# A change to a kernel

A Trainium2 kernel in raw Bass. Each change is traced through the code before it is run; then its result is given, and at the end why.

## The inputs

From the reference program:

~~~python
kernel_name = 'mk_gnn_preln_d2_gnn_r8_4c0f3e'
~~~

The reference program's inputs, by name, type and shape:

~~~text
x: float32 [12500, 160]
src: int32 [212500]
dst: int32 [212500]
edge_attr_16: float32 [212500, 16]
edge_attr_3: float32 [212500, 3]
edge_attr_4: float32 [212500, 4]
edge_attr_64: float32 [212500, 64]
node_vec1: float32 [12500, 1]
L0_gnn_Wfc1: float32 [16, 64]
L0_gnn_Wfc2: float32 [64, 192]
L0_gnn_Wsc0: float32 [64, 64]
L0_gnn_Wsc1: float32 [32, 32]
L0_gnn_Wl1_0: float32 [64, 64]
L0_gnn_Wl1_1: float32 [32, 32]
L0_gnn_Wl2_s: float32 [96, 64]
L0_gnn_Wl2_v: float32 [96, 32]
L0_gnn_Wa: float32 [96, 1]
L1_gnn_W_skip0: float32 [64, 96]
L1_gnn_W_skip1: float32 [32, 32]
L1_gnn_W_nl0: float32 [64, 64]
L1_gnn_W_nl1: float32 [32, 32]
L1_gnn_W_fc1: float32 [64, 64]
L1_gnn_W_fc2: float32 [64, 224]
L1_gnn_W_out_s: float32 [96, 96]
L1_gnn_W_out_v: float32 [128, 32]
~~~

## The kernel

This version passes the check below. Parts that the changes do not touch are left out, as marked.

~~~python
from contextlib import ExitStack
import numpy as np
import concourse.bass as bass
from concourse import mybir
F32 = mybir.dt.float32
BF16 = mybir.dt.bfloat16
I32 = mybir.dt.int32
ALU = mybir.AluOpType
ACT = mybir.ActivationFunctionType
AX = mybir.AxisListType
P = 128
N_NODES = 12500
# ... lines 13 to 17 left out
CHUNK_TILES = 8
# ... lines 19 to 21 left out
NCOL = NCHUNK * CHUNK_TILES
HALF = CHUNK_TILES // 2
# ... lines 24 to 27 left out
NBIN = 100
ST_TILES = 2
# ... lines 30 to 32 left out
SLOTS = 4
TURN = 12
PER_TURN = 2
# ... lines 36 to 45 left out
NCHUNK0 = NTURN * PER_TURN
# ... lines 47 to 55 left out
assert PER_TURN % 2 == 0 and MID % 2 == 0 and NBLK + BLOCK_LAG <= MID_STEPS + 2 and NCHUNK % SLOTS == 0
assert NHI * NLO >= NBIN and NCOL % PIECE == 0
# ... lines 58 to 60 left out
SQRT3 = 3.0 ** 0.5
DENOM = 32.0
LN_EPS = 1e-5
class Layer:
    pass
L0 = Layer()
L0.n = 0
L0.fc_in, L0.wnum, L0.nsh, L0.meta = 16, 192, 3, 6
L0.w_cols = ((128, 160), (0, 64), (64, 128), (160, 192))
L0.w_scale = ((0, 160, 64.0 ** -0.5), (160, 192, 64.0 ** -0.5 / SQRT3))
L0.skip_cols = (64, 96)
L0.agg = 449
L0.pw = 452
# ... lines 74 to 80 stand in the diff
L1.fc_in, L1.wnum, L1.nsh, L1.meta = 64, 224, 3, 5
L1.w_cols = ((0, 224),)
L1.w_scale = ((0, 64, 1 / DENOM), (64, 128, SQRT3 / DENOM), (128, 192, 1 / DENOM), (192, 224, SQRT3 * 2.0 ** -0.5 / DENOM))
L1.skip_cols = (96, 96)
L1.agg = 640
L1.pw = 448
L1.pieces_at = 0
L1.hot0 = (288, 160)
L1.hots = [(("p", 0), 2, ("4", 1), 3, ("p", 1), 4, ("3", 0), 5, ("4", 2), 6),
           (("4", 0), 0, ("p", 0), 2, ("p", 1), 4, ("4", 2), 6, ("3", 1), 8),
           (("4", 0), 0, ("3", 2), 1, ("p", 0), 2, ("4", 1), 3, ("p", 1), 4)]
L1.out_cols = 192
L1.kchunks = [128] * 5
L1.hot_bufs, L1.prod_bufs, L1.res_bufs, L1.add_lag = 4, 3, 3, 4
L1.accs, L1.stores, L1.store_lag = 12, 4, STORE_LAG
# ... lines 96 to 110 left out
def build(nc, t, out):
    est = ExitStack()
    g = Shared()
    with est:
        def sb(name, shape, dt, ctx=est):
            return ctx.enter_context(nc.sbuf_tensor(name, shape, dt))
        def sem(name, ctx=est):
            return ctx.enter_context(nc.semaphore(name))
        def dram(name, shape, dt):
            return nc.dram_tensor(name, shape, dt, kind="Internal").ap()
        g.ps = [est.enter_context(nc.psum_tensor(f"bank{i}", [P, 512], F32)) for i in range(2)]
        g.ps2 = [est.enter_context(nc.psum_tensor(f"pair{i}", [P, 2, 512], F32)) for i in range(3)]
# ... lines 123 to 129 left out
        g.iota_n = sb("iota_n", [P, P], F32)
        g.ones_f = sb("ones_f", [P, P], F32)
        g.lower_bf = sb("lower_bf", [P, P], BF16)
        g.upper_bf = sb("upper_bf", [P, P], BF16)
        g.iota_bin = sb("iota_bin", [P, NBIN], BF16)
# ... lines 135 to 148 left out
        g.base_node = sb("base_node", [P, NST], F32)
        g.same_block = sb("same_block", [P, NST], F32)
        g.count_c = [sb(f"count_c{n}", [NHI * NLO, 1], F32) for n in range(2)]
        g.bin_start = [sb(f"bin_start{n}", [1, NBIN], F32) for n in range(2)]
        g.hi1 = sb("hi1", [P, NCOL + CHUNK_TILES], BF16)
# ... lines 154 to 208 left out
            placed.append((g.wn_v[l.n][m:V0:3, V0 + 32 * m:V0 + 32 * m + 32], t[skip]))
    fc = []
    for l, name1, name2 in ((L0, "L0_gnn_Wfc1", "L0_gnn_Wfc2"), (L1, "L1_gnn_W_fc1", "L1_gnn_W_fc2")):
        for h in range(2):
            fc.append((g.w1[l.n][h * l.fc_in:(h + 1) * l.fc_in, 64 * h:64 * h + 64], t[name1]))
            col = 0
            for a, b in l.w_cols:
                fc.append((g.w2[l.n][64 * h:64 * h + 64, col:col + b - a], t[name2][:, a:b]))
                col += b - a
    plain = [(g.wn_s[0][:, 0:S0], t["L0_gnn_Wl1_0"]), (g.wn_s[0][:, S0:], t["L0_gnn_Wsc0"]),
             (g.wn_s[1][:, L1.skip_cols[0]:], t["L1_gnn_W_nl0"]), (g.wn_s[1][:, 0:L1.skip_cols[0]], t["L1_gnn_W_skip0"])]
    return fc, plain, placed
def wide(a, n, w):
# ... lines 222 to 230 stand in the diff
    r.red = sb("bin_red", [P, CHUNK_TILES], F32)
    r.same = sb("same", [P, group * CHUNK_TILES, CHUNK_TILES], BF16)
    r.below = sb("below", [P, group * CHUNK_TILES, CHUNK_TILES], BF16)
    r.inpart = sb("inpart", [P, group * CHUNK_TILES], F32)
    r.rank_f = [sb(f"rank_f{s}", [P, CHUNK_TILES], F32) for s in range(2)]
    r.hot_made, r.hot_ready, r.rank_ready, r.prod_ready, r.summed, r.ranked, r.same_ready, r.place_here = (
        sem(x) for x in ("bin_hot_made", "bin_hot_ready", "rank_ready", "bin_prod_ready", "summed", "ranked", "same_ready",
                         "place_here"))
    return r
def bin_hot(nc, dve, r, g, c, s, free):
    bin_one_hot(dve, r, g, c, s, free)
    bin_count(nc, dve, r, c, s, free)
# ... lines 243 to 249 stand in the diff
    if free is not None:
        dve.wait_ge(r.summed, free)
    dve.wait_ge(r.hot_made, c + 1)
    with nc.allow_low_precision(reason="counts up to eight are whole in bf16"):
        dve.tensor_reduce(r.count[s][:, :], r.hot[s][:, :, :].rearrange("p k b -> p b k"), AX.X,
                          ALU.add).then_inc(r.hot_ready, 1)
def rank_products(dve, r, c, s, again):
    dve.wait_ge(r.rank_ready, c + 1)
    if again:
        dve.wait_ge(r.ranked, c * 2 - 1)
    dve.tensor_tensor(r.prod[:, :, :], r.hot[s][:, :, :],
                      r.bank[:, 0:NBIN].rearrange("p (o b) -> p o b", o=1).to_broadcast([P, CHUNK_TILES, NBIN]),
                      ALU.mult).then_inc(r.prod_ready, 1)
def rank_reduce(dve, r, c, again):
    dve.wait_ge(r.prod_ready, c + 1)
# ... lines 265 to 267 left out
def rank_add(dve, r, c, s, free):
    if free is not None:
        dve.wait_ge(r.place_here, free)
    q = s % r.group
# ... lines 272 to 274 left out
def same_in_partition(dve, r, c):
    cols = lambda a: a.rearrange("p (c k) -> p c k", c=r.group)
    group = r.hi[:, bass.ds((c + r.c0) * CHUNK_TILES, r.group * CHUNK_TILES)]
    dve.tensor_tensor(
        r.same[:, :, :].rearrange("p (c k) j -> p c k j", c=r.group),
        cols(group).rearrange("p c (k o) -> p c k o", o=1).to_broadcast([P, r.group, CHUNK_TILES, CHUNK_TILES]),
        cols(group).rearrange("p c (o j) -> p c o j", o=1).to_broadcast([P, r.group, CHUNK_TILES, CHUNK_TILES]),
        ALU.is_equal).then_inc(r.same_ready, 1)
def below_in_partition(dve, r, g, it):
    dve.wait_ge(r.same_ready, it * 3 + 1)
    dve.tensor_tensor(
        r.below[:, :, :].rearrange("p (c k) j -> p c (k j)", c=r.group),
        r.same[:, :, :].rearrange("p (c k) j -> p c (k j)", c=r.group),
        g.tri[:, :, :].rearrange("p (o k) j -> p o (k j)", o=1).to_broadcast([P, r.group, CHUNK_TILES * CHUNK_TILES]),
        ALU.mult).then_inc(r.same_ready, 1)
def count_in_partition(dve, r, it, again):
    dve.wait_ge(r.same_ready, it * 3 + 2)
    if again:
# ... lines 293 to 301 stand in the diff
    x = Shared()
    x.l = l
    if scratch is None:
        scratch = sb("table_scratch", [P, 6 * NST], F32)[:, :]
    x.iota_u, x.done, x.blk, x.part, x.part2, x.part3 = (scratch[:, n * NST:(n + 1) * NST] for n in range(6))
    x.up = sb("up", [NBLK, 1], I32)
    x.tiles_i = sb("tiles_i", [NBLK, 1], I32)
    x.tiles_c = sb("tiles_c", [NBLK, 1], F32)
    x.ends_c = sb("ends_c", [NBLK, 1], F32)
    x.count_w = sb("count_w", [NBLK, P], F32)
    x.tiles_w = sb("tiles_w", [NBLK, P], F32)
    x.iota_ready, x.tab, x.tab_mm = (sem(n) for n in ("iota_ready", "tab", "tab_mm"))
    return x
def tables_dve(dve, x, g):
# ... lines 316 to 325 left out
    then(dve.tensor_scalar(x.count_w[:, :], g.ones_f[0:NBLK, :], count[0:NBLK, :], None, ALU.mult))
    then(dve.tensor_scalar(x.tiles_w[:, :], g.ones_f[0:NBLK, :], x.tiles_c[:, :], None, ALU.mult))
    dve.wait_ge(x.tab_mm, 1)
    then(dve.tensor_copy(x.ends_c[:, :], g.ps2[0][0:NBLK, 0, 0:1]))
# ... lines 330 to 333 left out
    then(dve.tensor_copy(two(x.blk), g.ps2[0][:, :, 0:HST]))
    then(dve.tensor_scalar(two(x.part), g.ps2[2][:, :, 0:HST], -float(ST), None, ALU.mult))
    then(dve.tensor_tensor(two(x.part2), g.ps2[1][:, :, 0:HST], two(x.part), ALU.add))
# ... lines 337 to 339 left out
    then(dve.tensor_scalar(g.base_node[:, :], x.blk, float(P), None, ALU.mult))
# ... lines 341 to 345 left out
def tables_pe(pe, x, g):
    pe.wait_ge(x.tab, 6)
    pe.matmul(g.ps2[0][0:NBLK, 0, 0:1], g.upto_f[0:NBLK, 0:NBLK], x.tiles_c[:, :], start=True,
              stop=True).then_inc(x.tab_mm, 1)
    pe.wait_ge(x.tab, 8)
    for k, w in enumerate((g.ones_f[0:NBLK, :], x.count_w[:, :], x.tiles_w[:, :])):
        for h in range(2):
            last = pe.matmul(g.ps2[k][:, h, 0:HST], w, x.done[0:NBLK, h * HST:(h + 1) * HST], start=True, stop=True)
    last.then_inc(x.tab_mm, 1)
    pe.wait_ge(x.tab, 11)
def weight_tile(pe, l, g, out, hT, k):
    h = slice(64 * (k // HALF), 64 * (k // HALF) + 64)
    return pe.matmul(out, hT[h, k % HALF * P:(k % HALF + 1) * P], g.w2[l.n][h, :], start=True, stop=True)
def sort_edges(nc, t, g):
    with ExitStack() as ctx:
        def sb(name, shape, dt):
            return ctx.enter_context(nc.sbuf_tensor(f"{name}_e", shape, dt))
        used = []
        def sem(name):
            used.append(nc.alloc_semaphore(f"{name}_e"))
            return used[-1]
# ... lines 367 to 382 left out
        hi0 = sb("hi0", [P, NCOL], BF16)
        hi = [hi0, g.hi1]
# ... lines 385 to 389 left out
        by_lo = sb("by_lo", [NHI * NLO, NLO], F32)
        spread = sb("spread", [NHI * NLO, NHI, NLO], F32)
        place = [sb(f"place{s}", [P, CHUNK_TILES], I32) for s in range(SLOTS)]
        rows = [sb(f"rows{s}", [P, CHUNK_TILES, L0.width], I32) for s in range(SLOTS)]
        meta = [sb(f"meta{s}", [P, CHUNK_TILES, L0.meta], I32) for s in range(2)]
        turned = [sb(f"turned{s}", [2 * L0.fc_in, HALF * P], F32) for s in range(2)]
        hT = [sb(f"hT{s}", [P, HALF * P], F32) for s in range(2)]
        attr = sb("attr", [P, NBLK], F32)
        bn = [sb(f"bn{s}", [P, 6], F32) for s in range(2)]
        mv = [sb(f"mv{s}", [P, 2], F32) for s in range(2)]
        std = [sb(f"std{s}", [P, 1], F32) for s in range(2)]
        rstd = [sb(f"rstd{s}", [P, 1], F32) for s in range(2)]
        scale = [sb(f"scale{s}", [P, 2], F32) for s in range(2)]
# ... lines 403 to 409 stand in the diff
        hid = g.ps[1]
        w_bank = [g.ps2[0][:, 0, :], g.ps2[0][:, 1, :], g.ps2[1][:, 0, :], g.ps2[1][:, 1, :]]
        bins = [g.ps2[n][0:NHI * NLO, 0, 0:CHUNK_TILES * NLO] for n in range(2)]
        small = [g.ps2[n][:, 1, :] for n in range(2)]
        turn_bank, out_bank = g.ps2[2][:, 0, :], g.ps2[2][:, 1, :]
        NPIECE = NCOL // PIECE
        NODE_TURNS = NBLK // 2
        ns, nv = S0 + L0.skip_cols[0], V0 + L0.skip_cols[1]
        block = ctx.enter_context(nc.Block())
        def behind(fn):
            def run_(step, it, s):
                if step is not None and not 0 <= step - 1 < NCHUNK:
                    return
# ... lines 423 to 437 left out
        def _(sp):
# ... lines 439 to 452 left out
            def chunk(step, it, s):
                c = it * SLOTS + s
                if step is None or step < NCHUNK:
# ... lines 456 to 459 left out
                    sp.dma_start(turned[s % 2][:, :],
                                 lanes(t["turned0"][bass.ds(c * 2 * L0.fc_in, 2 * L0.fc_in), :], SMALL_LANES)
                                 ).then_inc(turned_here[s % 2], 16)
                    sp.dma_start(meta[s % 2][:, :, :],
                                 lanes(t["meta0"][bass.ds(c * P, P), :], SMALL_LANES)).then_inc(meta_here[s % 2], 16)
                b = nodes(2)(step, it, s)
                if b is not None:
                    _, b, q, use = b
                    sp.wait_ge(feat_ready, b + 1)
                    sp.dma_start(g.feat_tab[0][bass.ds(b * P, P), :], feat[q][:, :]).then_inc(stored[q], 16)
# ... lines 470 to 473 left out
        def _(pool):
# ... lines 475 to 478 left out
            for m in (g.ones_f, g.lower_bf, g.upper_bf):
# ... lines 480 to 482 left out
            pool.memset(g.hi1[:, NCOL:], 0.0).then_inc(s_zero, 1)
# ... lines 484 to 488 left out
            pool.iota(g.iota_bin[:, :], [[1, NBIN]], base=0, channel_multiplier=0,
# ... lines 490 to 503 left out
            pool.iota(g.iota_n[:, :], [[1, P]], base=0, channel_multiplier=0,
                      allow_small_or_imprecise_dtypes=True).then_inc(s_const, 1)
            pool.wait_ge(piece_hot, 2 * NPIECE)
            pool.iota(x.iota_u, [[1, NST]], base=0, channel_multiplier=0,
                      allow_small_or_imprecise_dtypes=True).then_inc(x.iota_ready, 1)
            def scatter(step, it, s):
# ... lines 510 to 514 left out
                for k in range(CHUNK_TILES):
                    pool.indirect_dma_start(
                        out=g.sorted_rows[0], out_offset=bass.IndirectOffsetOnAxis(ap=place[s][:, k:k + 1], axis=0),
# ... lines 518 to 522 left out
        def _(act):
# ... lines 524 to 543 left out
            def to_place(step, it, s):
                c = it * SLOTS + s
                act.wait_ge(r.ranked, c * 2 + 2)
                act.activation(place[s][:, :], r.rank_f[s % 2][:, :], ACT.Copy).then_inc(r.place_here, 1)
# ... lines 548 to 561 left out
        def _(dve):
            def digits(n):
# ... lines 564 to 567 left out
                for i, (shift, out) in enumerate(((7, hi[n][:, 0:NCOL]), (10, digit_hi), (None, digit_lo))):
# ... lines 569 to 578 left out
            def piece_hots(n):
                for i in range(NPIECE):
# ... lines 581 to 584 left out
                    dve.tensor_tensor(hot_hi[j % 2][:, :, :], wide(g.iota_bin[:, 0:NHI], PIECE, NHI),
                                      tall(digit_hi[:, cols], PIECE, NHI), ALU.is_equal)
                    dve.tensor_tensor(hot_lo[j % 2][:, :, :], wide(g.iota_bin[:, 0:NLO], PIECE, NLO),
                                      tall(digit_lo[:, cols], PIECE, NLO), ALU.is_equal).then_inc(piece_hot, 1)
            def bin_counts(n):
# ... lines 590 to 606 left out
                dve.tensor_copy(g.bin_start[n][:, :], small[n][0:1, 8:8 + NBIN]).then_inc(bin_step, 1)
# ... lines 608 to 612 left out
                              ALU.add).then_inc(masks, 1)
            digits(0)
            piece_hots(0)
            digits(1)
            piece_hots(1)
            dve.wait_ge(masks, 2)
            bin_counts(0)
            bin_counts(1)
            dve.wait_ge(s_fc, 16 * len(fc))
            for l in (L0, L1):
                for a, b, c in l.w_scale:
                    dve.tensor_scalar(g.w2[l.n][:, a:b], g.w2[l.n][:, a:b], c, None, ALU.mult).then_inc(s_scaled, 1)
            dve.wait_ge(s_in, 32)
# ... lines 626 to 631 stand in the diff
                if step is None or step >= SLOTS:
                    dve.wait_ge(rows_sent[s], CHUNK_TILES * 16 * it)
                dve.tensor_copy(rows[s][:, :, L0.sh_at:L0.sh_at + 3].bitcast(F32), meta[s % 2][:, :, 1:4].bitcast(F32))
                dve.tensor_copy(rows[s][:, :, L0.key_at:L0.key_at + 1].bitcast(F32), meta[s % 2][:, :, 4:5])
                dve.tensor_copy(rows[s][:, :, L0.idx_at:L0.idx_at + 1], meta[s % 2][:, :, 5:6]).then_inc(copied, 1)
            def node_stats(st, b, q, use):
                xb = g.x_sb[:, bass.ds(b, 1), :].rearrange("p o d -> p (o d)")
                if st is None or st >= 2:
                    dve.wait_ge(root_ready, b - 1)
                    dve.wait_ge(h_ready, b - 1)
                dve.bn_stats(bn[q][:, :], xb).then_inc(stat, 1)
                dve.wait_ge(stat, b * 2 + 1)
                settle(dve, g.passed)
# ... lines 645 to 649 left out
            def node_move(st, b, q, use):
# ... lines 651 to 662 left out
                dve.tensor_scalar(scale[q][:, :], g.attr_s[:, 0:2, bass.ds(b, 1)].rearrange("p k o -> p (k o)"),
                                  rstd[q][:, :], None, ALU.mult).then_inc(s_scaled, 1)
            def node_finish(st, b, q, use):
# ... lines 666 to 668 left out
                if st is None or st >= 2:
                    dve.wait_ge(stored[q], 16 * use)
                a8, a32 = scale[q][:, 0:1], scale[q][:, 1:2]
                dve.tensor_scalar(feat[q][:, 0:S0], out_bank[:, 0:S0], a8, None, ALU.mult)
                dve.tensor_scalar(feat[q][:, S0:D], out_bank[:, ns:ns + V0], a32, None, ALU.mult)
                xs = g.x_sb[:, bass.ds(b, 1), 0:S0].rearrange("p o d -> p (o d)")
                xv = g.x_sb[:, bass.ds(b, 1), S0:D].rearrange("p o (v m) -> p (o m) v", m=3)
                dve.scalar_tensor_tensor(xs, out_bank[:, S0:ns], a8, xs, ALU.mult, ALU.add)
                dve.scalar_tensor_tensor(xv, out_bank[:, ns + V0:ns + nv].rearrange("p (m v) -> p m v", m=3), a32, xv,
                                         ALU.mult, ALU.add).then_inc(feat_ready, 1)
            def step_(step, it, s):
                c = it * SLOTS + s
                first = step is not None and step < 1
# ... lines 682 to 687 stand in the diff
                b = nodes(0)(step, it, s)
                if b is not None:
                    node_stats(*b)
                if not first:
                    rank_reduce(dve, r, c - 1, step is None or step >= 2)
                if step is None or step < NCHUNK:
                    copy_meta(step, it, s)
                b = nodes(1)(step, it, s)
                if b is not None:
                    node_move(*b)
                if not first:
                    rank_add(dve, r, c - 1, s - 1, c - 2 if step is None or step >= 3 else None)
                b = nodes(2)(step, it, s)
# ... lines 701 to 708 left out
        def _(pe):
# ... lines 710 to 717 left out
                                       start=(i == 0 and q == 0),
                                       stop=(i == NPIECE - 1 and q == PIECE // CHUNK_TILES - 1))
                    mm.then_inc(piece_used, 1)
            def starts(n):
                pe.wait_ge(bin_step, 5 * n + 3)
                pe.matmul(small[n][0:NHI * NLO, 0:1], spread[:, :, :].rearrange("p h l -> p (h l)"),
                          g.ones_f[0:NHI * NLO, 0:1], start=True, stop=True).then_inc(start_mm, 1)
                pe.wait_ge(bin_step, 5 * n + 4)
                pe.matmul(small[n][0:1, 8:8 + NBIN], g.count_c[n][:, :], g.before_f[0:NHI * NLO, 0:NBIN],
                          start=True, stop=True).then_inc(start_mm, 1)
                pe.wait_ge(bin_step, 5 * n + 5)
            piece_sums(0)
            piece_sums(1)
# ... lines 731 to 737 stand in the diff
                pe.wait_ge(turned_here[s % 2], 16 * (it * 2 + s // 2 + 1))
                if step is None or step >= 1:
                    pe.wait_ge(hT_ready, c)
                pe.matmul(hid[:, :], g.w1[0][:, :], turned[s % 2][:, :], start=True, stop=True).then_inc(hid_ready, 1)
            def weights(step, it, s):
                c = it * SLOTS + s
                pe.wait_ge(hT_ready, c + 1)
                for n in (0, 2):
                    if step is None or step >= 1:
                        pe.wait_ge(evicted, c * 4 + n - 2)
                    for k in range(2):
                        for i in PAIRS[n:n + 2]:
                            mm = weight_tile(pe, L0, g, w_bank[i][:, k * L0.wnum:(k + 1) * L0.wnum], hT[s % 2], 2 * i + k)
# ... lines 751 to 767 left out
            def step_(step, it, s):
# ... lines 769 to 772 left out
                if step is None or step < NCHUNK:
                    if step is None or step >= 1:
                        pe.wait_ge(r.prod_ready, c)
                        count_up(pe, r, (s - 1) % 2, g.upper_bf).then_inc(r.summed, 1)
                    pe.wait_ge(r.hot_ready, c + 1)
                    count_up(pe, r, s % 2, g.lower_bf).then_inc(r.rank_ready, 1)
# ... lines 779 to 788 left out
def middle(nc, t, g):
# ... lines 790 to 802 left out
    with ExitStack() as ctx:
        def sb(name, shape, dt):
            return ctx.enter_context(nc.sbuf_tensor(f"{name}_c", shape, dt))
        def sem(name):
            return ctx.enter_context(nc.semaphore(f"{name}_c"))
# ... lines 808 to 819 left out
        turned = [sb(f"turned{h}", [2 * L1.fc_in, HALF * P], F32) for h in range(2)]
        hT = [sb(f"hT{h}", [P, HALF * P], F32) for h in range(2)]
        place = [sb(f"place{h}", [P, CHUNK_TILES], I32) for h in range(2)]
# ... lines 823 to 835 left out
        r = rank_buffers(L1, sb, sem, g, g.ps[0], g.hi1, place, 2, NCHUNK0)
        x = table_buffers(g, L1, sb, sem)
        hid = g.ps[1]
        w_bank = {0: g.ps2[0][:, 0, :], 2: g.ps2[0][:, 1, :], 1: g.ps2[0][:, 0, :], 3: g.ps2[0][:, 1, :]}
        agg_bank, res = g.ps2[1][:, 0, :], g.ps2[1][:, 1, :]
        turn_bank, out_bank = g.ps2[2][:, 0, :], g.ps2[2][:, 1, :]
        block = ctx.enter_context(nc.Block())
        @block.sync
        def _(sp):
            def load_turned(c, h):
                sp.dma_start(turned[h][:, :],
                             lanes(t["turned1"][bass.ds((c + NCHUNK0) * 2 * L1.fc_in, 2 * L1.fc_in), :], WIDE_LANES)
                             ).then_inc(turned_here[h], 16)
            def load_meta(c, h):
                sp.dma_start(meta[h][:, :, :],
                             lanes(t["meta1"][bass.ds((c + NCHUNK0) * P, P), :], SMALL_LANES)).then_inc(meta_here[h], 16)
            def load_agg(step, it, s):
# ... lines 853 to 855 left out
                sp.dma_start(agg[s][:, 0:L0.agg], g.agg_tab[0][bass.ds(b * P, P), :]).then_inc(here[s], 16)
            def store(step, it, s):
                b = it * DEEP + s
                sp.wait_ge(feat_ready, b + 1)
                sp.dma_start(g.feat_tab[1][bass.ds(b * P, P), :],
                             feat[s][:, :, :].rearrange("p h c -> p (h c)")[:, V0:V0 + D]).then_inc(stored[s], 16)
                sp.dma_start(g.skip_tab[bass.ds(b * P, P), :].rearrange("p (h c) -> p h c", h=2),
# ... lines 863 to 889 left out
        def _(pool):
            pool.iota(x.iota_u, [[1, NST]], base=0, channel_multiplier=0,
                      allow_small_or_imprecise_dtypes=True).then_inc(x.iota_ready, 1)
            def send(step, it, s):
# ... lines 894 to 898 left out
                for k in range(CHUNK_TILES):
                    pool.indirect_dma_start(
                        out=g.sorted_rows[1], out_offset=bass.IndirectOffsetOnAxis(ap=place[s][:, k:k + 1], axis=0),
# ... lines 902 to 906 left out
        def _(pe):
# ... lines 908 to 910 left out
            offsets_from_start(pe, r, g)
            hidden(0, 0)
            tables_pe(pe, x, g)
            def counts(step, it, s):
                w = chunk(step, it, s, 0)
                if w is not None:
                    c, h, n, known = w
                    if known >= 1:
                        pe.wait_ge(r.prod_ready, c)
                        count_up(pe, r, 1 - h, g.upper_bf).then_inc(r.summed, 1)
                    pe.wait_ge(r.hot_ready, c + 1)
                    count_up(pe, r, h, g.lower_bf).then_inc(r.rank_ready, 1)
# ... lines 923 to 980 left out
        def _(act):
# ... lines 982 to 997 left out
            def prepare(step, it, s):
# ... lines 999 to 1013 left out
                if w is not None:
                    c, h, n, known = w
                    act.wait_ge(r.ranked, c * 2 + 2)
                    act.activation(place[h][:, :], r.rank_f[h][:, :], ACT.Copy).then_inc(r.place_here, 1)
# ... lines 1018 to 1048 left out
        def _(dve):
# ... lines 1050 to 1089 left out
            def add_conv(step, it, s):
# ... lines 1091 to 1097 left out
                dve.tensor_tensor(c[:, 2:3], c[:, 1:2], g.attr_s[:, 2, bass.ds(b, 1)], ALU.mult).then_inc(chain, 1)
# ... lines 1099 to 1102 left out
                xs = g.x_sb[:, bass.ds(b, 1), 0:S0].rearrange("p o d -> p (o d)")
                xv = g.x_sb[:, bass.ds(b, 1), S0:D].rearrange("p o (v m) -> p (o m) v", m=3)
# ... lines 1105 to 1107 left out
            def node_stats(step, it, s):
                b = it * DEEP + s
                q = s % 2
                xb = g.x_sb[:, bass.ds(b, 1), :].rearrange("p o d -> p (o d)")
# ... lines 1112 to 1136 left out
def messages(nc, t, l, g):
    used = []
    with ExitStack() as ctx:
        def sb(name, shape, dt):
            return ctx.enter_context(nc.sbuf_tensor(f"{name}_m{l.n}", shape, dt))
        def sem(name):
            used.append(nc.alloc_semaphore(f"{name}_m{l.n}"))
            return used[-1]
        sends = l.n == 0
        rows = [sb(f"rows{s}", [P, ST_TILES, l.width], I32) for s in range(HELD)]
        feat = [sb(f"feat{s}", [P, ST_TILES, D], F32) for s in range(RING)]
        hot = [sb(f"hot{s}", [P, ST_TILES, 1 if sends else 4, P], F32) for s in range(l.hot_bufs)]
        prods = l.prod_bufs
        prod = [sb(f"prod{s}", [P, ST_TILES, l.pw], F32) for s in range(prods)]
        acc = [sb(f"acc{s}", [P, l.agg], F32) for s in range(l.accs)]
# ... lines 1152 to 1159 stand in the diff
            scaled, made = outer_ready, inner_ready
            later = [sb(f"later{h}", [P, CHUNK_TILES, L1.width], I32) for h in range(2)]
            meta = [sb(f"meta{h}", [P, CHUNK_TILES, L1.meta], I32) for h in range(2)]
            turned = [sb(f"turned{h}", [2 * L1.fc_in, HALF * P], F32) for h in range(2)]
            hT = [sb(f"hT{h}", [P, HALF * P], F32) for h in range(2)]
            place = [sb(f"place{h}", [P, CHUNK_TILES], I32) for h in range(2)]
            sq = sb("sq", [P, CHUNK_TILES, 3], F32)
            dist = [sb(f"dist{n}", [P, CHUNK_TILES], F32) for n in range(3)]
            turned_here = [sem(f"turned_here{h}") for h in range(2)]
            meta_here = [sem(f"meta_here{h}") for h in range(2)]
# ... lines 1170 to 1182 stand in the diff
                if step is not None and not 0 <= step - lag < NST:
                    return
                q = s - lag
                fn(None if step is None else step - lag, it + q // TURN if q < 0 else it, q % TURN)
            return run_
        def use(it, s, ring):
            return it * (TURN // ring) + s // ring
        def window(step, it, s, part):
            if not sends or s not in WINDOW or WINDOW[s][1] != part or (step is not None and step >= STEPS):
                return None
            j = WINDOW[s][0]
            return it * PER_TURN + j, j % 2, it * (PER_TURN // 2) + j // 2, j if step is not None and it == 0 else 99
        block = ctx.enter_context(nc.Block())
        @block.sync
        def _(sp):
            def group(step, it, s):
# ... lines 1199 to 1201 left out
                if step is None or step >= HELD:
                    sp.wait_ge(acc_ready, u + GROUP - HELD + 1)
                    settle(sp, g.passed)
                _, first = nc.values_load_multi_w_load_instructions(
                    g.first_row[0:1, bass.ds(u, GROUP)], engines=[mybir.EngineType.SP], min_val=0, max_val=E_PAD - ST,
                    skip_runtime_bounds_check_because="the table's rows are cut off there")
                for n in range(GROUP):
                    slot = (s + n) % HELD
                    sp.dma_start(rows[slot][:, :, :],
                                 lanes(g.sorted_rows[l.n][bass.ds(first[n], ST), :].rearrange(
                                     "(p k) w -> p (k w)", k=ST_TILES), WIDE_LANES)).then_inc(rows_here[slot], 16)
            turns(sp, STEPS, TURN, group, upto=NST // TURN)
        @block.gpsimd
        def _(pool):
            def gather(step, it, s):
                u = it * TURN + s
                pool.wait_ge(rows_here[s % HELD], 16 * (use(it, s, HELD) + 1))
                if step is None or step >= RING:
                    pool.wait_ge(prod_ready, u - RING + 1)
                settle(pool, g.passed)
                for k in range(ST_TILES):
                    pool.indirect_dma_start(
                        out=feat[s % RING][:, k, :], out_offset=None, in_=g.feat_tab[l.n],
                        in_offset=bass.IndirectOffsetOnAxis(ap=rows[s % HELD][:, k, l.idx_at:l.idx_at + 1], axis=0)
                    ).then_inc(feat_here[s % RING], 16)
            def send(step, it, s):
# ... lines 1228 to 1232 left out
                h, c = (j - 1) % 2, it * PER_TURN + j - 1
# ... lines 1234 to 1238 left out
                for k in (2 * i, 2 * i + 1):
                    pool.indirect_dma_start(
                        out=g.sorted_rows[1], out_offset=bass.IndirectOffsetOnAxis(ap=place[h][:, k:k + 1], axis=0),
                        in_=later[h][:, k, :], in_offset=None).then_inc(sent[h], 16)
            def step_(step, it, s):
                if step is None or step < NST:
                    gather(step, it, s)
                if sends and (step is None or step >= 6):
                    send(step, it, s)
            turns(pool, STEPS, TURN, step_, tail=6 if sends else 0, upto=NST // TURN)
            if sends:
                for h in range(2):
                    pool.wait_ge(sent[h], CHUNK_TILES * 16 * (NCHUNK0 // 2))
        @block.tensor
        def _(pe):
# ... lines 1254 to 1259 stand in the diff
            def prepare(step, it, s):
                w = window(step, it, s, 0)
                if w is not None:
                    c, h, n, known = w
                    if known >= 1:
                        pe.wait_ge(r.prod_ready, c)
                        count_up(pe, r, 1 - h, g.upper_bf).then_inc(r.summed, 1)
                    pe.wait_ge(r.hot_ready, c + 1)
                    count_up(pe, r, h, g.lower_bf).then_inc(r.rank_ready, 1)
                    pe.wait_ge(hT_ready, c + 1)
                    hidden(1 - h, n + h)
                for part, at in ((1, 1), (2, 4)):
# ... lines 1272 to 1281 left out
            def sums(step, it, s):
                u = it * TURN + s
                out = res[s % l.res_bufs]
                pe.wait_ge(hot_ready, u + 1)
                pe.wait_ge(scaled, u + 1)
                pe.wait_ge(made, u + 1)
                if step is None or step >= l.res_bufs:
                    pe.wait_ge(acc_ready, u - l.res_bufs + 2)
                if sends:
                    for k in range(ST_TILES):
                        mm = pe.matmul(out[:, 0, :], hot[s % l.hot_bufs][:, k, 0, :], prod[s % prods][:, k, 0:l.agg],
                                       start=(k == 0), stop=(k == ST_TILES - 1))
                    mm.then_inc(sum_ready, 1)
# ... lines 1295 to 1297 left out
                for k in range(ST_TILES):
                    for q in range(4):
# ... lines 1300 to 1310 left out
                        bank, col = col // 320, col % 320
                        dst = out[:, bank, col:col + n]
                        if q > 0 and d > 1:
                            dst = dst.rearrange("p (n c) -> p n c", n=per)
                        mm = pe.matmul(dst, hot[s % l.hot_bufs][:, k, q, :], rhs, start=(k == 0 and col == 0),
                                       stop=(k == ST_TILES - 1), skip_group_check=True)
                mm.then_inc(sum_ready, 1)
# ... lines 1318 to 1321 left out
            if sends:
                pe.wait_ge(r.prod_ready, NCHUNK0)
                count_up(pe, r, (NCHUNK0 - 1) % 2, g.upper_bf).then_inc(r.summed, 1)
        @block.scalar
        def _(act):
            def scale_hot(step, it, s):
                u = it * TURN + s
                act.wait_ge(hot_ready, u + 1)
                if step is None or step >= l.hot_bufs:
                    act.wait_ge(sum_ready, u - l.hot_bufs + 1)
                for k in range(ST_TILES):
                    for q in range(3):
                        ins = act.activation(hot[s % l.hot_bufs][:, k, 1 + q, :], hot[s % l.hot_bufs][:, k, 0, :], ACT.Copy,
                                             scale=rows[s % HELD][:, k, l.sh_at + q:l.sh_at + q + 1].bitcast(F32))
                ins.then_inc(hot_scaled, 1)
            def outer(step, it, s):
                u = it * TURN + s
                act.wait_ge(part_ready, u * 2 + 1)
                if step is None or step >= prods:
                    act.wait_ge(sum_ready, u - prods + 1)
# ... lines 1342 to 1347 left out
            def load_turned(c, h):
                act.dma_start(turned[h][:, :],
                              lanes(t["turned1"][bass.ds(c * 2 * L1.fc_in, 2 * L1.fc_in), :], WIDE_LANES)
# ... lines 1351 to 1355 left out
            def load_meta(c, h):
                act.dma_start(meta[h][:, :, :],
                              lanes(t["meta1"][bass.ds(c * P, P), :], SMALL_LANES)).then_inc(meta_here[h], 16)
            def prepare(step, it, s):
# ... lines 1360 to 1370 left out
                for part, at in ((1, 3), (2, 5)):
                    w = window(step, it, s, at)
                    if w is not None:
# ... lines 1374 to 1386 left out
                        if part == 2:
                            act.wait_ge(r.ranked, c * 2 + 2)
                            act.activation(place[h][:, :], r.rank_f[h][:, :], ACT.Copy).then_inc(r.place_here, 1)
            def store(step, it, s):
# ... lines 1391 to 1394 left out
                act.wait_ge(acc_ready, done + 1 if step is None or done < NST else NST + 1)
                settle(act, g.passed)
                _, fields = nc.values_load_multi_w_load_instructions(
                    g.table[0:1, bass.ds(u + STORE_LAG - l.store_lag, l.stores), :].rearrange("p u c -> p (u c)"),
                    engines=[mybir.EngineType.Activation], min_val=0, max_val=SPARE,
                    skip_runtime_bounds_check_because="the table holds block numbers and flags")
                for n in range(l.stores):
# ... lines 1402 to 1406 left out
                    act.dma_start(g.agg_tab[l.n][bass.ds(fields[2 * n] * P, P), :], acc[q][:, :],
# ... lines 1408 to 1413 left out
                prepare(step, it, s)
                store(step, it, s)
            if sends:
                for c in range(2):
                    load_turned(c, c)
                    load_meta(c, c)
                hidden_act(0, 0)
            turns(act, STEPS, TURN, step_, tail=l.store_lag, upto=NST // TURN)
            for s in range(l.accs):
                act.wait_ge(acc_stored[s], 16 * ((NST - s + l.accs - 1) // l.accs))
            if sends:
                for h in range(2):
                    act.wait_ge(turned_here[h], 16 * (NCHUNK0 // 2 + 2 - h))
# ... lines 1427 to 1432 stand in the diff
                bin_hot(nc, dve, r, g, 0, 0, None)
            dve.memset(acc[l.accs - 1][:, :], 0.0).then_inc(acc_ready, 1)
            def prepare(step, it, s):
                w = window(step, it, s, 0)
                if w is not None:
                    c, h, n, known = w
                    dve.wait_ge(meta_here[h], 16 * (n + 1))
                    e3 = meta[h][:, :, 0:3].bitcast(F32)
                    if known >= 1:
                        dve.wait_ge(norm, c * 2)
                    dve.tensor_tensor(sq[:, :, :], e3, e3, ALU.mult).then_inc(norm, 1)
                    if WINDOW[s][0] == 0:
                        same_in_partition(dve, r, c)
# ... lines 1446 to 1476 left out
                        dve.wait_ge(sent[h], CHUNK_TILES * 16 * n)
                    dve.tensor_copy(later[h][:, :, L1.key_at:L1.key_at + 1].bitcast(F32), meta[h][:, :, 3:4])
                    dve.tensor_copy(later[h][:, :, L1.idx_at:L1.idx_at + 1], meta[h][:, :, 4:5])
                    dve.wait_ge(inverse, c + 1)
                    dve.tensor_tensor(later[h][:, :, L1.sh_at:L1.sh_at + 3].bitcast(F32), meta[h][:, :, 0:3].bitcast(F32),
                                      dist[2][:, :].rearrange("p (k o) -> p k o", o=1).to_broadcast([P, CHUNK_TILES, 3]),
                                      ALU.mult).then_inc(copied, 1)
            def one_hots(step, it, s):
                u = it * TURN + s
                dve.wait_ge(rows_here[s % HELD], 16 * (use(it, s, HELD) + 1))
                if step is None or step >= l.hot_bufs:
                    dve.wait_ge(sum_ready, u - l.hot_bufs + 1)
                    if not sends:
# ... lines 1490 to 1496 stand in the diff
                w = rows[s % HELD][:, :, 0:l.wnum].bitcast(F32)
                f, out_p = feat[s % len(feat)], prod[s % prods]
                def scalars(wcol, pcol, d):
                    return dve.tensor_tensor(
                        out_p[:, :, pcol:pcol + 64 * d].rearrange("p k (q c) -> p k q c", q=2)[:, :, :, 0:32],
                        w[:, :, wcol:wcol + 64].rearrange("p k (q c) -> p k q c", q=2),
                        f[:, :, 0:S0].rearrange("p k (q c) -> p k q c", q=2), ALU.mult)
                def vectors(wcol, pcol, m0, m1, d):
                    n = m1 - m0
                    return dve.tensor_tensor(
                        out_p[:, :, pcol:pcol + 32 * d * n].rearrange("p k (m c) -> p k m c", m=n)[:, :, :, 0:32],
                        w[:, :, wcol:wcol + 32].rearrange("p k (o c) -> p k o c", o=1).to_broadcast([P, ST_TILES, n, 32]),
                        f[:, :, S0 + 32 * m0:S0 + 32 * m1].rearrange("p k (m c) -> p k m c", m=n), ALU.mult)
                return w, f, scalars, vectors
            def first_products(step, it, s):
# ... lines 1512 to 1514 left out
                if step is None or step >= prods:
                    dve.wait_ge(sum_ready, u - prods + 1)
# ... lines 1517 to 1531 left out
            def other_products(step, it, s):
# ... lines 1533 to 1535 left out
                if sends:
                    half = part[s % 2]
                    vectors(0, 0, 0, 3, 1)
                    scalars(32, 96, 1).then_inc(prod_ready, 1)
# ... lines 1540 to 1545 left out
                else:
# ... lines 1547 to 1549 left out
                    vectors(160, p0 + 32, 2, 3, 1).then_inc(prod_ready, 1)
            def add_up(step, it, s):
                u = it * TURN + s
                q = s % l.accs
                dve.wait_ge(sum_ready, u + 1)
                dve.wait_ge(acc_ready, u + 1)
                if step is None or step >= l.accs:
                    dve.wait_ge(acc_stored[q], 16 * use(it, s, l.accs))
                prev, same = acc[(s - 1) % l.accs], g.same_block[:, bass.ds(u, 1)]
                n = res[0].shape[1]
                half = lambda a: a[:, :].rearrange("p (h c) -> p h c", h=n)
                dve.scalar_tensor_tensor(half(acc[q]), half(prev), same, res[s % l.res_bufs], ALU.mult, ALU.add).then_inc(acc_ready, 1)
            def step_(step, it, s):
# ... lines 1563 to 1565 left out
                stage(l.add_lag, add_up)(step, it, s)
                stage(2, other_products)(step, it, s)
            turns(dve, STEPS, TURN, step_, tail=l.add_lag, upto=NST // TURN)
            if sends:
                dve.wait_ge(r.summed, NCHUNK0)
                dve.tensor_copy(g.bin_start[1][:, :], r.bank[0:1, 0:NBIN]).then_inc(r.summed, 1)
                dve.wait_ge(r.summed, NCHUNK0 + 1)
    clear(nc, used)
def node_sums(nc, l, g, extra):
# ... lines 1575 to 1582 left out
    with ExitStack() as ctx:
        def sb(name, shape, dt):
            return ctx.enter_context(nc.sbuf_tensor(f"{name}_s{l.n}", shape, dt))
        def sem(name):
            return ctx.enter_context(nc.semaphore(f"{name}_s{l.n}"))
# ... lines 1588 to 1602 left out
        def _(sp):
            def step_(step, it, s):
                b = it * DEEP + s
                if step is None or step < NBLK:
                    if step is None or step >= DEEP:
                        sp.wait_ge(e.done, b - DEEP + 1)
                    sp.dma_start(e.agg[s][:, 0:l.agg], g.agg_tab[l.n][bass.ds(b * P, P), :]).then_inc(e.here[s], 16)
# ... lines 1610 to 1614 left out
        def _(pe):
            e.pe_first(pe)
            def trans(step, it, s):
# ... lines 1618 to 1623 left out
                for k, n in enumerate(l.kchunks):
                    mm = pe.transpose(g.ps2[s % 2][0:n, k // 4, (k % 4) * P:(k % 4 + 1) * P],
                                      e.agg[s][:, k * P:k * P + n], g.ident[:, :])
                mm.then_inc(e.t_ready, 1)
            def product(step, it, s):
# ... lines 1629 to 1632 left out
                for k, n in enumerate(l.kchunks):
                    mm = pe.matmul(g.ps[s % 2][:, 0:l.out_cols], e.aggT[s % 2][0:n, k, :], g.w_out[l.n][0:n, k, :],
# ... lines 1635 to 1641 left out
        def _(act):
            def move(step, it, s):
# ... lines 1644 to 1648 left out
                ins = act.activation(e.aggT[s % 2][:, 0:min(full, 4), :],
                                     g.ps2[s % 2][:, 0, 0:min(full, 4) * P].rearrange("p (k c) -> p k c", c=P), ACT.Copy)
                if l.n == 1:
                    ins = act.activation(e.aggT[s % 2][:, 4, :], g.ps2[s % 2][:, 1, 0:P], ACT.Copy)
# ... lines 1653 to 1666 left out
def node_sums1(nc, out, g):
    l = L1
    def extra(e, sb, sem):
# ... lines 1670 to 1677 left out
        def load(sp, step, it, s):
# ... lines 1679 to 1681 left out
            sp.dma_start(skip[s][:, :], g.skip_tab[bass.ds(b * P, P), :]).then_inc(e.here[s], 16)
# ... lines 1683 to 1688 left out
        def finish(dve, step, it, s):
# ... lines 1690 to 1694 left out
            dve.tensor_tensor(pre[s % 2][:, :], g.ps[s % 2][:, 0:192], skip[s][:, :], ALU.add).then_inc(pre_ready, 1)
# ... lines 1696 to 1705 left out
            dve.tensor_tensor(y[s][:, :], res_sb[s % 2][:, :], g.x_sb[:, bass.ds(b, 1), :].rearrange("p o d -> p (o d)"),
# ... lines 1707 to 1711 left out
        def store(sp, step, it, s):
            b = it * DEEP + s
            sp.wait_ge(e.done, b + 1)
            sp.dma_start(out[bass.ds(b * P, P), :], y[s][:, :]).then_inc(stored[s], 16)
# ... lines 1716 to 1731 left out
def kernel(**inputs):
# ... lines 1733 to 1750 left out
    turned1 = np.concatenate([_turned(a["edge_attr_64"]), np.ones((6 * L1.fc_in, HALF * P), np.float32)])
# ... lines 1752 to 1758 left out
~~~

## The check

Each version is built for the chip and then run in the instruction-level simulator with its race detector on. The run must end, and the outputs must be finite and agree with the reference within bounds. A version can fail by a data race, a semaphore race, a deadlock, NaN or inf, wrong values, a read of memory that it has not written, or a refusal by the build. The simulator fills memory that was never written with NaN and refuses most reads of bytes that still belong to an earlier tile.

## Change 1, to the kernel above

~~~diff
--- before.py
+++ after.py
@@ -74,7 +74,7 @@
 L0.ones_at, L0.outer_at, L0.inner_at = 160, 161, 353
 L0.out_cols = 161
 L0.kchunks = [128] * 4
-L0.hot_bufs, L0.prod_bufs, L0.res_bufs, L0.add_lag = 4, 4, 4, 4
+L0.hot_bufs, L0.prod_bufs, L0.res_bufs, L0.add_lag = 4, 4, 3, 4
 L0.accs, L0.stores, L0.store_lag = 6, 2, 6
 L1 = Layer()
 L1.n = 1
@@ -222,9 +222,10 @@
     return a.rearrange("p (o b) -> p o b", o=1).to_broadcast([P, n, w])
 def tall(a, n, w):
     return a.rearrange("p (k o) -> p k o", o=1).to_broadcast([P, n, w])
-def rank_buffers(l, sb, sem, g, bank, hi, place, group=HALF, c0=0):
+def rank_buffers(l, sb, sem, g, bank, hi, place, group=HALF, c0=0, iota=None):
     r = Shared()
     r.l, r.bank, r.hi, r.place, r.group, r.c0 = l, bank, hi, place, group, c0
+    r.iota = g.iota_bin[:, :] if iota is None else iota
     r.hot = [sb(f"bin_hot{s}", [P, CHUNK_TILES, NBIN], BF16) for s in range(2)]
     r.count = [sb(f"bin_count{s}", [P, NBIN], BF16) for s in range(2)]
     r.prod = sb("bin_prod", [P, CHUNK_TILES, NBIN], F32)
@@ -243,7 +244,7 @@
 def bin_one_hot(dve, r, g, c, s, free):
     if free is not None:
         dve.wait_ge(r.prod_ready, free)
-    dve.tensor_tensor(r.hot[s][:, :, :], wide(g.iota_bin[:, :], CHUNK_TILES, NBIN),
+    dve.tensor_tensor(r.hot[s][:, :, :], wide(r.iota, CHUNK_TILES, NBIN),
                       tall(r.hi[:, bass.ds((c + r.c0) * CHUNK_TILES, CHUNK_TILES)], CHUNK_TILES, NBIN),
                       ALU.is_equal).then_inc(r.hot_made, 1)
 def bin_count(nc, dve, r, c, s, free):
@@ -293,9 +294,11 @@
         dve.wait_ge(r.ranked, it * 2 * r.group)
     dve.tensor_reduce(r.inpart[:, :], r.below[:, :, :], AX.X, ALU.add).then_inc(r.same_ready, 1)
     dve.wait_ge(r.same_ready, it * 3 + 3)
-def offsets_from_start(pe, r, g):
-    pe.matmul(r.bank[:, 0:NBIN], g.ones_f[0:1, :], g.bin_start[r.l.n][:, :], start=True, stop=False,
+def offsets_from_start(pe, r, g, first=True):
+    pe.matmul(r.bank[:, 0:NBIN], g.ones_f[0:1, :], g.bin_start[r.l.n][:, :], start=first, stop=False,
               skip_group_check=True)
+def iota_to(pe, g, out, n):
+    return pe.matmul(out, g.ones_f[0:1, :], g.iota_n[0:1, 0:n], start=True, stop=True, skip_group_check=True)
 def count_up(pe, r, s, which):
     return pe.matmul(r.bank[:, 0:NBIN], which[:, :], r.count[s][:, :], start=False, stop=True, skip_group_check=True)
 def table_buffers(g, l, sb, sem, scratch=None):
@@ -403,7 +406,8 @@
         node_h = [sb(f"node_h{s}", [P, D], F32) for s in range(2)]
         node_hT = [sb(f"node_hT{s}", [P, 2, P], F32) for s in range(2)]
         feat = [sb(f"feat{s}", [P, D], F32) for s in range(2)]
-        r = rank_buffers(L0, sb, sem, g, g.ps[0], hi0, place)
+        r = rank_buffers(L0, sb, sem, g, g.ps[0], hi0, place, iota=g.ps[0][:, P:P + NBIN])
+        iota_made = sem("iota_made")
         x = table_buffers(g, L0, sb, sem, scratch[:, :].bitcast(F32))
         fc, plain, placed = weight_loads(t, g)
         all_w = 16 * (len(plain) + len(placed))
@@ -626,6 +630,7 @@
             for k, c in enumerate((64.0 ** -0.5, 32.0 ** -0.5, 96.0 ** -0.5)):
                 dve.tensor_scalar(g.attr_s[:, k, :], attr[:, :], c, None, ALU.mult).then_inc(s_scaled, 1)
             dve.wait_ge(s_scaled, 9)
+            dve.wait_ge(iota_made, 1)
             def copy_meta(step, it, s):
                 c = it * SLOTS + s
                 dve.wait_ge(meta_here[s % 2], 16 * (it * 2 + s // 2 + 1))
@@ -682,6 +687,8 @@
                 if step is not None and step == NODE_TURNS * SLOTS + 4:
                     tables_dve(dve, x, g)
                 if step is None or step < NCHUNK:
+                    if not first:
+                        dve.wait_ge(r.rank_ready, c)
                     bin_hot(nc, dve, r, g, c, s % 2, c - 1 if step is None or step >= 2 else None)
                 if not first:
                     rank_products(dve, r, c - 1, (s - 1) % 2, step is None or step >= 2)
@@ -731,7 +738,8 @@
             pe.wait_ge(s_const, 8)
             for n in range(2):
                 starts(n)
-            offsets_from_start(pe, r, g)
+            iota_to(pe, g, r.iota, NBIN).then_inc(iota_made, 1)
+            offsets_from_start(pe, r, g, first=False)
             pe.wait_ge(s_scaled, 9)
             def hidden(step, it, s):
                 c = it * SLOTS + s
@@ -1152,8 +1160,8 @@
         rows_here = [sem(f"rows_here{s}") for s in range(HELD)]
         feat_here = g.feat_here[l.n]
         acc_stored = [sem(f"acc_stored{s}") for s in range(l.accs)]
-        hot_ready, hot_scaled, prod_ready, sum_ready, acc_ready = (
-            sem(x) for x in ("hot_ready", "hot_scaled", "prod_ready", "sum_ready", "acc_ready"))
+        hot_ready, hot_scaled, prod_ready, sum_ready, acc_ready, iota_made = (
+            sem(x) for x in ("hot_ready", "hot_scaled", "prod_ready", "sum_ready", "acc_ready", "iota_made"))
         if sends:
             part = [sb(f"part{s}", [P, ST_TILES, S0 + V0], F32) for s in range(2)]
             part_ready, inner_ready, outer_ready = (sem(x) for x in ("part_ready", "inner_ready", "outer_ready"))
@@ -1170,13 +1178,15 @@
             sent = g.sent[0]
             hid_ready, hT_ready, w_ready, evicted, norm, root_ready, inverse, copied = (
                 sem(x) for x in ("hid_ready", "hT_ready", "w_ready", "evicted", "norm", "root_ready", "inverse", "copied"))
-            r = rank_buffers(L1, sb, sem, g, g.ps2[2][:, 0, :], g.hi1, place, PER_TURN)
+            iota = g.ps2[1][:, 1, 0:P]
+            r = rank_buffers(L1, sb, sem, g, g.ps2[2][:, 0, :], g.hi1, place, PER_TURN, iota=iota[:, 0:NBIN])
             hid = g.ps2[2][:, 1, :]
             w_bank = {i: g.ps2[0][:, n % 2, :] for n, i in enumerate(PAIRS)}
             res = [b[:, 0:l.agg].rearrange("p (o c) -> p o c", o=1)
-                   for b in (g.ps[0], g.ps[1], g.ps2[1][:, 0, :], g.ps2[1][:, 1, :])]
+                   for b in (g.ps[0], g.ps[1], g.ps2[1][:, 0, :])]
         else:
             scaled, made = hot_scaled, prod_ready
+            iota = g.ps[0][:, 0:P]
             res = [g.ps2[2 - s][:, :, 0:l.agg // 2] for s in range(l.res_bufs)]
         def stage(lag, fn):
             def run_(step, it, s):
@@ -1254,6 +1264,7 @@
             def hidden(h, n):
                 pe.wait_ge(turned_here[h], 16 * (n + 1))
                 pe.matmul(hid[:, :], g.w1[1][:, :], turned[h][:, :], start=True, stop=True).then_inc(hid_ready, 1)
+            iota_to(pe, g, iota, P).then_inc(iota_made, 1)
             if sends:
                 offsets_from_start(pe, r, g)
                 hidden(0, 0)
@@ -1427,6 +1438,7 @@
                     act.wait_ge(meta_here[h], 16 * (NCHUNK0 // 2 + 1))
         @block.vector
         def _(dve):
+            dve.wait_ge(iota_made, 1)
             if sends:
                 for s in range(prods):
                     dve.memset(prod[s][:, :, l.ones_at:l.ones_at + 1], 1.0)
@@ -1490,7 +1502,7 @@
                         dve.wait_ge(hot_scaled, u - l.hot_bufs + 1)
                 for k in range(ST_TILES):
                     ins = dve.tensor_scalar(
-                        hot[s % l.hot_bufs][:, k, 0, :], g.iota_n[:, :], g.base_node[:, bass.ds(u, 1)],
+                        hot[s % l.hot_bufs][:, k, 0, :], iota, g.base_node[:, bass.ds(u, 1)],
                         rows[s % HELD][:, k, l.key_at:l.key_at + 1].bitcast(F32), ALU.add, ALU.is_equal)
                 ins.then_inc(hot_ready, 1)
             def forms(s):
~~~

### Trace

**Step 1. The hunks.**
- H1: `L0.res_bufs` goes from 4 to 3.
- H2, H3: `rank_buffers` gains `r.iota`; `bin_one_hot` reads `r.iota` in place of the SBUF `g.iota_bin`.
- H4: `offsets_from_start` gains `first`; new `iota_to` is a matmul `ones_f[0:1,:]` by `iota_n[0:1,0:n]` with `start=True`.
- H5: in `sort_edges`, `r.iota = g.ps[0][:, 128:228]`, and `r.bank` is `g.ps[0]`; new semaphore `iota_made`.
- H6, H7: DVE waits `iota_made >= 1` before its loop, and `r.rank_ready >= c` before `bin_hot` when `not first`.
- H8: PE runs `iota_to`, then `offsets_from_start(first=False)`.
- H9, H10: in `messages`, new `iota_made`; L0 takes `iota = g.ps2[1][:, 1, 0:P]` and drops that bank from `res`; L1 takes `iota = g.ps[0][:, 0:P]`.
- H11, H12, H13: PE `iota_to` at the start; DVE waits on it; `one_hots` reads `iota` in place of `g.iota_n`.

**Step 2. Operands.** `iota_to` has K=1, M=128, N=100 or 128, all fp32, within one bank; partition p receives 0..n-1. `iota_n` is the last printed `s_const` producer, and PE passes `pe.wait_ge(s_const, 8)` first; the increments that make up 8 are partly left out. `bin_one_hot` has one PSUM tensor input (fp32 `r.iota`) and one SBUF input; `one_hots` has one PSUM tensor and two fp32 SBUF pointer scalars. Both outputs are SBUF. The limit of one PSUM tensor input holds.

**Step 3. Written-bits in `sort_edges`.** Does `start=False` in `offsets_from_start` add onto stale data? The Trainium skill, PSUM — Partial Sum Buffer, states that a first matmul clears the bits of the whole 2 KiB bank on the quadrants written, and that a later matmul overwrites where the bit is clear. `iota_to` writes 128 partitions, so all of `g.ps[0]` is cleared and columns 128..227 are set. Columns 0..99 are clear, so the offsets overwrite and set them, and each `count_up` (`start=False`) accumulates. No later `start=True` touches `g.ps[0]` in the printed loop (`hid` is `g.ps[1]`). The values are right, provided the builder lowers it so.

**Step 4. A new DVE reader of bank `g.ps[0]`.** Before the change `bin_one_hot` read only SBUF. It now reads the bank that `count_up` writes. The same page states that a TensorE write and a VectorE read on one bank and quadrant collide even on disjoint columns, so columns 128..227 against 0..99 give no protection. Every PE write to the bank needs a semaphore order against every `bin_one_hot`.

PE, step c: wait `prod_ready >= c`, upper(c-1), `summed`+1; wait `hot_ready >= c+1`, lower(c), `rank_ready`+1.
DVE, step c: wait `rank_ready >= c` (c ≥ 1), `bin_one_hot(c)`, `hot_made`+1, wait `hot_made >= c+1`, reduce, `hot_ready`+1; then `rank_products(c-1)`, `prod_ready`+1.

**Step 5. Trips c ≥ 1.**
- c=1: `bin_one_hot(1)` waits `rank_ready >= 1`, so lower(0) is complete. Upper(0) needs `prod_ready >= 1`, from `rank_products(0)`, which DVE issues after `dve.wait_ge(r.hot_made, 2)`; the read has finished. Lower(1) needs `hot_ready >= 2`, also after the read, and PE issues it after upper(0).
- c=2: `rank_ready >= 2` means lower(1) is complete. Matmuls start and complete in program order, as the PSUM page gives for TensorE, so upper(0) is complete. Upper(1) needs `prod_ready >= 2`, produced after `hot_made >= 3`.
- c=5: `rank_ready >= 5` covers lower(4) and upper(3); upper(4) needs `prod_ready >= 5`, after `hot_made >= 6`.
- Last, c=NCHUNK-1: the same relation. At step NCHUNK `bin_hot` is skipped.

The new wait in H7 closes the steady state. It cannot deadlock: `rank_ready = c` needs `hot_ready >= c` (DVE step c-1) and `prod_ready >= c-1` (also step c-1).

**Step 6. Trip c=0.** `first` is true at step 0, so the H7 wait is skipped, and `free` is None, so `bin_one_hot(0)` waits for nothing inside. Its only order against PE on this bank is `dve.wait_ge(iota_made, 1)`. The PE lines are:

`iota_to(pe, g, r.iota, NBIN).then_inc(iota_made, 1)`
`offsets_from_start(pe, r, g, first=False)`

The increment sits on `iota_to`. The offsets matmul follows with no wait and no increment, and writes `g.ps[0][:, 0:100]` on all 128 partitions. The next PE increment after it is `hid_ready` or `rank_ready`. Does DVE see either before `bin_one_hot(0)`? `tables_dve` runs only at step `NODE_TURNS * SLOTS + 4`. After H6 come definitions, then `step_`, whose first instruction at step 0 is `bin_hot`. `rank_ready` reaches 1 only after `hot_ready >= 1`, which follows the read. Does PE wait on the read before the write? The offsets matmul has no wait in front of it, and the DVE's `s_scaled` wait comes after it. So the DVE read of columns 128..227 and the PE write of columns 0..99 share bank `g.ps[0]`, all four quadrants, with no order either way. When DVE is parked at `iota_made`, the two start together. The loop driver `turns` and DVE lines 701 to 708 are left out; no printed line adds a wait. This is a PSUM bank conflict.

**Step 7. `messages`, L0 banks.** `res` is `ps[0]`, `ps[1]`, `ps2[1]` half 0; `w_bank` is `ps2[0]`; `r.bank` and `hid` are the halves of `ps2[2]`; `iota` has `ps2[1]` half 1 alone. `iota_to` is its only writer, DVE its only printed reader, after `iota_made >= 1`. `offsets_from_start` here keeps `start=True` on a different bank. For c up to NCHUNK0, `r.iota` is `iota[:, 0:100]`, inside the written 128 columns.

**Step 8. `res_bufs` = 3.** TURN=12 is a multiple of 3, so `s % 3` equals `u % 3`. `acc_ready` is 1 after the memset and u+2 after `add_up(u)`. `sums(u)` waits `acc_ready >= u - 3 + 2`: u=3 needs 2, which is `add_up(0)`, the reader of slot 0; u=14 needs 13, `add_up(11)`, slot 2. The reuse is ordered. Deadlock question: `add_up(u-3)` runs at DVE step u+1 (`add_lag` 4), and `add_up(u)` at step u+4. `one_hots(u)` needs `sums(u-4)`, which needs `add_up(u-7)` from step u-3. `first_products(u)` needs `sums(u-4)` likewise. Every wait points to an earlier DVE step on the printed lags; the lag of PE `sums` (lines 1318 to 1321) is left out.

**Step 9. `messages`, L1.** `res` is `ps2[2]`, `ps2[1]`, `ps2[0]`; `g.ps[0]` holds only `iota`. The previous users of `g.ps[0]` and `ps2[1]` half 1 lie in earlier blocks. `middle` keeps the SBUF default, so its `g.ps[0]` gains no reader. `iota_made` goes through `sem`, hence into `used`, and is cleared with the rest.

**Step 10. Weighing.** Operands, written-bits, the steady-state waits and both `messages` layers close. One pair stays open, in the first phase: `bin_one_hot(0)` reading `g.ps[0]` against the `offsets_from_start` matmul into the same bank. It is unordered on every schedule and is met before anything in `messages`. The doubt is whether the detector tracks PSUM per bank rather than per byte, or whether the timing leaves the two apart; the Trainium skill does not say. The forecast is a data race by bank conflict.

Verdict before the run: it fails with a data race (chance of passing: 40 in 100).

### Result

The version failed with a data race.

~~~text
PsumBankConflict: PSUM bank conflict (core 0): DVE READ(bank0) and the earlier PE WRITE(bank0) both use PSUM bank 0, partitions 0-31, and nothing orders them: the earlier instruction is PE instruction #422 and engine DVE is only synchronized with PE instructions through #421.
Prior Instruction I-2967 :  PE Matmult out=[dt.float32@bank0_set:[[512, 128], [1, 100]]] in=[dt.float32@bin_start0_set:[[100, 1], [1, 100]], dt.float32@ones_f_set:[[128, 1], [1, 128]]] start_tensor_calc=False stop_tensor_calc=False tile_size=(32, 128) tile_position=(0, 0) 
Current Instruction I-1627 : DVE TensorTensor wait:S[iota_made_e]>=1 out=[dt.bfloat16@bin_hot0_e_set:[[800, 128], [1, 800]]] in=[dt.float32@bank0_set+128:[[512, 128], [0, 8], [1, 100]], dt.bfloat16@hi0_e_set:[[1664, 128], [1, 8], [0, 100]]] op=AluOpType.is_equal  update:S[bin_hot_made_e]++1
~~~

## Trying a fix

Step 6 found this. I-2967, PE #422, is the `offsets_from_start` matmul into `bank0`; `iota_made` certifies PE only through #421, `iota_to`. I-1627 is `bin_one_hot(0)`, reading `bank0_set+128`. H8 placed the increment one matmul early. Moving it onto the last writer orders both.

~~~diff
--- before.py
+++ after.py
@@ -296,6 +296,6 @@
     dve.wait_ge(r.same_ready, it * 3 + 3)
 def offsets_from_start(pe, r, g, first=True):
-    pe.matmul(r.bank[:, 0:NBIN], g.ones_f[0:1, :], g.bin_start[r.l.n][:, :], start=first, stop=False,
-              skip_group_check=True)
+    return pe.matmul(r.bank[:, 0:NBIN], g.ones_f[0:1, :], g.bin_start[r.l.n][:, :], start=first, stop=False,
+                     skip_group_check=True)
 def iota_to(pe, g, out, n):
     return pe.matmul(out, g.ones_f[0:1, :], g.iota_n[0:1, 0:n], start=True, stop=True, skip_group_check=True)
@@ -739,6 +739,6 @@
             for n in range(2):
                 starts(n)
-            iota_to(pe, g, r.iota, NBIN).then_inc(iota_made, 1)
-            offsets_from_start(pe, r, g, first=False)
+            iota_to(pe, g, r.iota, NBIN)
+            offsets_from_start(pe, r, g, first=False).then_inc(iota_made, 1)
             pe.wait_ge(s_scaled, 9)
             def hidden(step, it, s):
~~~

The existing wait `iota_made >= 1` now follows #422, and #421 completes before it in PE order, so the first one-hot has both writes behind it. The count stays 1 and PE waits on nothing new, so no deadlock arises. Later trips have the `rank_ready` and `prod_ready` chain; in `messages` the iota has a bank of its own. The left-out users of `g.ps[0]` and the left-out `sums` lag remain risks that the first failure may have hidden. Chance of passing: 87 in 100.

The patched version passed the check.

The run confirms that one increment on the offsets matmul orders the first one-hot behind both set-up writes, and it shows no further fault; the patched version was not run on a chip. The patch cures the fault and keeps every part of the change. It gives up only the overlap of that read with the offsets matmul, which was the collision itself. In `messages`, in both layers, `iota_to` is the only printed matmul into the bank that holds the iota, so no like edit is needed there.

## Why change 1 failed

The rule comes from the Trainium skill, PSUM — Partial Sum Buffer: two engines collide per bank and quadrant, whatever the columns. Before the change `bin_one_hot` read the SBUF `g.iota_bin`; the DVE's printed reads of the bank in the loop were those of `rank_products`, which waits on `rank_ready`. On a chip. The page reports a collision error and wrong data for the reader where the two overlap in time; this kernel on a chip is not run.

The trace in hindsight. The forecast of the trace was right, and by the real cause. Step 6 decided it. One phrase there misnames a wait: "the DVE's `s_scaled` wait comes after it". The wait after the offsets matmul is `pe.wait_ge(s_scaled, 9)`, on PE; `dve.wait_ge(s_scaled, 9)` precedes `dve.wait_ge(iota_made, 1)`. The finding is unaffected.

The message settles the doubt of step 10: the detector reports this pair by bank and partition range although its columns are disjoint. It also shows that the lines left out in step 6 add no wait that orders this read after the offsets matmul. Steps 2, 8 and 9 rested partly on left-out lines; the patched version passes the simulator with those places unchanged.

To carry over. When an operand of a DVE instruction moves from SBUF into a PSUM bank that another engine also uses, list every access of that engine to the same bank and quadrants, set-up matmuls included, and check that each is ordered before or after every DVE read. Where the set-up matmuls are to come first and a matmul's increment is to order them before DVE, that increment must sit on the last of them or on a later matmul. Check the first trip separately where the loop's wait is skipped.
